# A change to a kernel

A Trainium2 kernel in raw Bass. Each change is traced through the code before it is run; then its result is given, and at the end why.

## The inputs

The reference program's inputs, by name, type and shape:

~~~text
x: float32 [4, 256, 256]
ctx_2048: float32 [4, 256, 256]
itok_BxS_13_99985: int32 [4, 256]
L0_attn_Wq: float32 [256, 256]
L0_attn_Wk: float32 [256, 256]
L0_attn_Wv: float32 [256, 256]
L0_attn_Wo: float32 [256, 256]
L0_xattn_gamma: float32 []
L0_ffn_w_up: float32 [512, 256]
L0_ffn_w_down: float32 [256, 512]
L1_attn_Wq: float32 [256, 32, 64]
L1_attn_bq: float32 [32, 64]
L1_attn_Wk: float32 [256, 8, 64]
L1_attn_bk: float32 [8, 64]
L1_attn_Wv: float32 [256, 8, 64]
L1_attn_bv: float32 [8, 64]
L1_attn_Wo: float32 [32, 64, 256]
L1_attn_bo: float32 [256]
L1_attn_sinks: float32 [32]
L1_ffn_gate_w: float32 [32, 256]
L1_ffn_Wg: float32 [32, 256, 96]
L1_ffn_Wu: float32 [32, 256, 96]
L1_ffn_Wd: float32 [32, 96, 256]
L1_ffn_cWg: float32 [16, 256, 128]
L1_ffn_cWu: float32 [16, 256, 128]
L1_ffn_cWd: float32 [16, 128, 256]
~~~

## The kernel

This version passes the check below. Parts that the changes do not touch are left out, as marked.

~~~python
import numpy as np
import concourse.bass as bass
from concourse import mybir
from contextlib import ExitStack
F32 = mybir.dt.float32
F32R = mybir.dt.float32r
BF16 = mybir.dt.bfloat16
U32 = mybir.dt.uint32
ALU = mybir.AluOpType
ACT = mybir.ActivationFunctionType
AX = mybir.AxisListType
B, S, D = 4, 256, 256
P = 128
NT = B * S // P
KD = D // P
# ... lines 16 to 20 left out
NE, INTER = 32, 96
NC, CINTER = 16, 128
TOPK = 4
# ... lines 24 to 27 left out
def need(eng, sem, value):
    if not (isinstance(value, int) and value <= 0):
        eng.wait_ge(sem, value)
# ... lines 31 to 34 left out
        self.eng, self.sem, self.n = eng, sem, 0
    def link(self, ins):
        self.n += 1
        ins.then_inc(self.sem, 1)
        self.eng.wait_ge(self.sem, self.n)
# ... lines 40 to 42 left out
    def sb(self, name, shape, dt=F32):
        return self.stack.enter_context(self.nc.sbuf_tensor(name, shape, dt))
    def ps(self, name, shape, dt=F32):
        return self.stack.enter_context(self.nc.psum_tensor(name, shape, dt))
    spent = []
    def sem(self, name):
        sem = self.nc.alloc_semaphore(name)
        if self.passing:
            Store.spent.append(sem)
        return sem
# ... lines 53 to 60 left out
def attention(nc, consts, name, units, stage_q, stage_k, stage_v, out_of, *, width, pairs, mask=None, causal=False,
              scale=1.0, sinks_of=None):
    NB = units // 2
    with ExitStack() as stack:
        st = Store(nc, stack)
# ... lines 66 to 92 left out
        normed = st.sem(name + "_normed")
        turned = st.sem(name + "_turned")
# ... lines 95 to 100 left out
        ident = consts["ident"]
        block = stack.enter_context(nc.Block())
# ... lines 103 to 119 left out
        def _(pool):
            pool.memset(Vs[:], 0.0).then_inc(cleared, 1)
            for w in range(2):
                stage_k(pool, KM[:, w], w, w, 0).then_inc(staged_k, 1)
            def norm(k, u):
                pool.wait_ge(recip, k + 1)
                p = Pr[:, u % 4, :, 0:keys(u)]
                pool.tensor_tensor(p, p, rd[:, u % 4, :].unsqueeze(2).to_broadcast([P, 4, keys(u)]),
                                   ALU.mult).then_inc(normed, 1)
            def rounds(I, last_round):
                for u in range(4):
                    k = 4 * I + u
                    if u % 2 == 1 and not last_round:
                        pool.wait_ge(scored, k + 1)
                        hold(pool, passed_p)
                        stage_k(pool, KM[:, u // 2], 2 * I + 2 + u // 2, u // 2,
                                I + 1).then_inc(staged_k, 1)
                    norm(k, u)
            rounds(0, False)
            with pool.Fori(1, NB - 1) as I:
                rounds(I, False)
            rounds(NB - 1, True)
        @block.tensor
        def _(pe):
            def body(k, u, I):
# ... lines 145 to 156 left out
                if lags(k, u, I, 3) and (current(I) or u < 3):
                    v = (u - 3) % 4
                    pe.wait_ge(normed, k - 2)
# ... lines 160 to 165 left out
                    last.then_inc(turned, 1)
# ... lines 167 to 186 left out
        def _(act):
            def body(k, u, I):
                if lags(k, u, I, 3) and (current(I) or u < 3):
                    v = (u - 3) % 4
                    act.wait_ge(turned, k - 2)
                    need(act, mixed, k - 4)
                    n = keys(v) // P
                    nc.scalar.activation(PT[:, v % 2, 0:2, 0:n, :], psT[:, 0:2, 0:n, :],
                                         ACT.Copy).then_inc(copied_a, 1)
# ... lines 196 to 201 left out
                if current(I):
# ... lines 203 to 205 left out
                    for h in range(4):
                        src = Sm[:, u % 2, h, 0:n] if mask is not None else psS[:, u % 2, h, 0:n]
                        last = nc.scalar.activation(Pr[:, u, h, 0:n], src, ACT.Exp,
                                                    bias=nm[:, u, h:h + 1], scale=scale,
# ... lines 210 to 215 left out
        def _(dve):
            for w in range(2):
                stage_q(Qs[:, w], w, w, 0).then_inc(staged_q, 1)
            def body(k, u, I):
# ... lines 220 to 234 left out
                if before:
                    dve.wait_ge(expd, k)
                    if sinks_of is not None:
                        nc.vector.tensor_tensor(den[:, v, :], den[:, v, :], es[:, v, :],
                                                ALU.add).then_inc(summed, 1)
# ... lines 240 to 253 left out
                if current(I) and sinks_of is not None:
                    dve.wait_ge(maxed, 2 * k + 2)
                    nc.vector.tensor_tensor(sk[:, u, :], nm[:, u, :], sinks, ALU.add).then_inc(shifted, 1)
                if lags(k, u, I, 3) and (current(I) or u < 3):
                    v = (u - 3) % 4
                    dve.wait_ge(turned, k - 2)
# ... lines 260 to 272 left out
class Norm:
    def __init__(self, nc, consts, st, name):
# ... lines 275 to 284 left out
        self.normed = st.sem(name + "_normed")
    def begin(self, dve):
        self.chain = Chain(dve, self.chain_sem)
    def stat(self, t, last=None):
# ... lines 289 to 299 left out
    def root(self, act):
        act.wait_ge(self.has_var, 1)
        self.nc.scalar.activation(self.std[:, :], self.mv[:, :, 1], ACT.Sqrt,
                                  bias=self.eps[:, 0:1]).then_inc(self.has_std, 1)
    def apply(self, dve, out):
        dve.wait_ge(self.has_std, 1)
        self.chain.link(self.nc.vector.reciprocal(self.rstd[:, :], self.std[:, :]))
        for t in range(NT):
            self.nc.vector.tensor_scalar(out[:, t, :], self.R[:, t, :], self.mv[:, t, 0:1],
                                         self.rstd[:, t:t + 1], ALU.subtract,
                                         ALU.mult).then_inc(self.normed, 1)
def staggered(stages):
    for time in range(NT + len(stages) - 1):
        for s in reversed(range(len(stages))):
            if 0 <= time - s < NT and stages[s] is not None:
                stages[s](time - s)
# ... lines 316 to 319 left out
        self.scale = st.sb("w_scale", [P, 2])
def project_0(nc, c, XT, W0, QT, KT, V, WU, WD, ternary, loads):
    with ExitStack() as stack:
        st = Store(nc, stack)
        ps = st.ps("p0_ps", [P, 8, 512])
# ... lines 325 to 337 left out
        block = stack.enter_context(nc.Block())
        jobs = [(a, half, n) for a in range(2) for half in range(KD) for n in range(2)]
        @block.tensor
        def _(pe):
            for i, (a, half, n) in enumerate(jobs):
                pe.wait_ge(loads["w0" + "qk"[a]], 16)
                pe.wait_ge(loads["xT%d" % n], 16)
# ... lines 345 to 361 left out
            nc.tensor.matmul(ps[:, 0, 0:2], c["ones"], wabs[:, :], start=True, stop=True).then_inc(w_mean, 1)
# ... lines 363 to 393 left out
        def _(pool):
            for i, (a, half, n) in enumerate(jobs):
                pool.wait_ge(rot, 2 * (i + 1))
                out = (QT, KT)[a].rearrange("p (b h) s -> p b h s", h=KD)[:, 2 * n:2 * n + 2, half, :]
                pool.tensor_tensor(out, T1[:, i % 2, :].rearrange("p (b s) -> p b s", b=2),
                                   T2[:, i % 2, :].rearrange("p (b s) -> p b s", b=2),
                                   ALU.add).then_inc(roped, 1)
        @block.scalar
        def _(act):
            for t in range(NT):
                act.wait_ge(v_made, t + 1)
                out = V.rearrange("p (b g) k c -> p b g k c", g=4)[:, t // 2, :, t % 2, :]
                nc.scalar.activation(out, ps[:, 4 + t % 4, 0:D].rearrange("p (g c) -> p g c", g=4),
                                     ACT.Copy).then_inc(v_kept, 1)
def output_norm(nc, c, name, X, product, tiles_in=None):
    with ExitStack() as stack:
        st = Store(nc, stack)
        ps = st.ps(name + "_ps", [P, 4, 512])
        ln = Norm(nc, c, st, name)
        made = st.sem(name + "_made")
        taken = st.sem(name + "_taken")
        block = stack.enter_context(nc.Block())
        @block.tensor
        def _(pe):
            for t in range(NT):
                need(pe, taken, t - 3)
                product(pe, ps[:, t % 4, 0:D], t).then_inc(made, 1)
        @block.vector
        def _(dve):
            ln.begin(dve)
            for t in range(NT):
                dve.wait_ge(made, t + 1)
                nc.vector.tensor_tensor(ln.R[:, t, :], ps[:, t % 4, 0:D], X[:, t, :],
                                        ALU.add).then_inc(taken, 1)
                dve.wait_ge(taken, t + 1)
                ln.stat(t)
            ln.apply(dve, X)
        @block.scalar
        def _(act):
            ln.root(act)
def cross_norm(nc, c, X, Y, gamma):
    with ExitStack() as stack:
        st = Store(nc, stack)
        ln = Norm(nc, c, st, "lx")
        block = stack.enter_context(nc.Block())
        @block.vector
        def _(dve):
            ln.begin(dve)
            for t in range(NT):
                last = nc.vector.scalar_tensor_tensor(
                    out=ln.R[:, t, :], in0=Y[:, t, :], scalar=gamma[:, 0:1], in1=X[:, t, :],
                    op0=ALU.mult, op1=ALU.add)
            ln.chain.link(last)
            ln.stats_of(range(NT))
            ln.apply(dve, X)
        @block.scalar
        def _(act):
            ln.root(act)
def feed_forward_0(nc, c, X, HAD, ternary, loads):
    with ExitStack() as stack:
        st = Store(nc, stack)
        TU, TD, wsc = ternary.TU, ternary.TD, ternary.scale
        xt = st.sb("ff_xt", [P, KD, P])
# ... lines 457 to 471 left out
        sc = st.sb("ff_sc", [P, 2, NT])
        dq = st.sb("ff_dq", [P, 2, NT])
        psX = st.ps("ff_psX", [P, 512])
# ... lines 475 to 481 left out
        ln = Norm(nc, c, st, "ff")
# ... lines 483 to 485 left out
        ident, identb = c["ident"], c["identb"]
# ... lines 487 to 493 left out
        block = stack.enter_context(nc.Block())
        @block.tensor
        def _(pe):
            pe.wait_ge(loads["had"], 16)
            def x_turn(t):
# ... lines 499 to 502 left out
                last.then_inc(s["xT"], 1)
            def rotate(t):
                pe.wait_ge(s["xt"], t + 1)
# ... lines 506 to 544 left out
            def down(t):
# ... lines 546 to 550 left out
                last.then_inc(s["down"], 1)
# ... lines 552 to 554 left out
        def _(act):
            def keep_xt(t):
                act.wait_ge(s["xT"], t + 1)
                need(act, s["rot"], t)
                nc.scalar.activation(xt[:, :, :], psX[:, 0:D].rearrange("p (k t) -> p k t", k=KD),
                                     ACT.Copy).then_inc(s["xt"], 1)
            def round1(t):
                act.wait_ge(s["q1"], t + 1)
                need(act, s["q1T"], t)
                nc.scalar.activation(q1b[:, :], q1[:, :], ACT.Copy, bias=-MAGIC).then_inc(s["q1b"], 1)
            def keep_q1(t):
                act.wait_ge(s["q1T"], t + 1)
                need(act, s["up"], t)
                nc.scalar.activation(q1T[:, :, :], psQ[:, 0:D].rearrange("p (k t) -> p k t", k=KD),
                                     ACT.Copy).then_inc(s["q1Tc"], 1)
            def relu(t):
                act.wait_ge(s["up"], t + 1)
                nc.scalar.activation(hr[:, :], psU[:, :], ACT.Relu,
                                     scale=dq[:, 0, t:t + 1]).then_inc(s["hr"], 1)
# ... lines 574 to 576 left out
            def keep_h(t):
                act.wait_ge(s["hT"], t + 1)
                need(act, s["rot2"], t)
                nc.scalar.activation(hT[:, :, :], psH[:, :, :], ACT.Copy).then_inc(s["hTc"], 1)
            def keep_rot2(t):
                act.wait_ge(s["rot2"], t + 1)
                need(act, s["mixed"], t - 1)
                nc.scalar.activation(z[:, t % 2], psR2.rearrange("p (b n) -> p b n", b=4),
                                     ACT.Copy).then_inc(s["rot2c"], 1)
            def round2(t):
                act.wait_ge(s["q2"], t + 1)
                need(act, s["q2T"], t)
                nc.scalar.activation(q2b[:, :], q2[:, :], ACT.Copy, bias=-MAGIC).then_inc(s["q2b"], 1)
            def keep_q2(t):
                act.wait_ge(s["q2T"], t + 1)
                need(act, s["down"], t)
                nc.scalar.activation(q2T[:, :, :], psQ2[:, 0:I0].rearrange("p (k t) -> p k t", k=4),
                                     ACT.Copy).then_inc(s["q2Tc"], 1)
# ... lines 595 to 598 left out
        def _(pool):
            link = Chain(pool, s["pool"]).link
            def mix(t):
                pool.wait_ge(s["rot2c"], t + 1)
                need(pool, s["mixed"], t)
                r = t % 2
                pool.tensor_tensor(half[:, 0::2, :], z[:, r, 0::2, :], z[:, r, 1::2, :], ALU.add)
                link(pool.tensor_tensor(half[:, 1::2, :], z[:, r, 0::2, :], z[:, r, 1::2, :], ALU.subtract))
                need(pool, s["q2"], t - 1)
                pool.tensor_tensor(full[:, r, 0:2, :], half[:, 0:2, :], half[:, 2:4, :], ALU.add)
                pool.tensor_tensor(full[:, r, 2:4, :], half[:, 0:2, :], half[:, 2:4, :],
                                   ALU.subtract).then_inc(s["mixed"], 1)
            for t in range(NT):
                mix(t)
        @block.vector
        def _(dve):
            ln.begin(dve)
            link = ln.chain.link
            def quantise(jobs):
# ... lines 618 to 633 left out
                each(lambda i, t, src, out, norm, done: nc.vector.tensor_scalar(
                    out, out, -127.0, MAGIC, ALU.max, ALU.add).then_inc(s[done], 1))
# ... lines 636 to 647 left out
            def take(t):
                dve.wait_ge(s["down"], t + 1)
                nc.vector.scalar_tensor_tensor(out=ln.R[:, t, :], in0=psY[:, 0:D],
                                               scalar=dq[:, 1, t:t + 1], in1=X[:, t, :],
                                               op0=ALU.mult, op1=ALU.add).then_inc(s["taken"], 1)
                dve.wait_ge(s["taken"], t + 1)
# ... lines 654 to 659 left out
def project_1(nc, c, X, W1, BIAS, QT, KT, V, loads):
    CH = (NQ1 + 2 * NKV1) // 512
    with ExitStack() as stack:
        st = Store(nc, stack)
        xt = st.sb("p1_xt", [P, 2, KD, P])
# ... lines 665 to 668 left out
        ps = st.ps("p1_ps", [P, 2, 512])
        psX = st.ps("p1_psX", [P, 512])
        psT = st.ps("p1_psT", [P, 2, 2, 512])
        xT = st.sem("p1_xT")
# ... lines 673 to 678 left out
        turned = st.sem("p1_turned")
        kept = st.sem("p1_kept")
        block = stack.enter_context(nc.Block())
# ... lines 682 to 686 left out
        def _(pe):
            pe.wait_ge(loads["w1"], 16)
            def turn_x(t):
# ... lines 690 to 693 left out
                last.then_inc(xT, 1)
            def turn(r):
                t, ch = rotary[r]
                pe.wait_ge(roped, r + 1)
                need(pe, kept, r - 1)
                for j in range(4 if ch < 4 else 8):
                    last = nc.tensor.transpose(psT[:, r % 2, j // 4, (j % 4) * P:(j % 4 + 1) * P],
                                               qr[:, r % 2, j * P:(j + 1) * P], c["ident"][:, :])
                last.then_inc(turned, 1)
# ... lines 703 to 722 left out
        def _(act):
            def keep_x(t):
                act.wait_ge(xT, t + 1)
                need(act, made, (t - 1) * CH)
                nc.scalar.activation(xt[:, t % 2, :, :], psX[:, 0:D].rearrange("p (k t) -> p k t", k=KD),
                                     ACT.Copy).then_inc(xk, 1)
            keep_x(0)
            for r, (t, ch) in enumerate(rotary):
                if ch == 2 and t + 1 < NT:
                    keep_x(t + 1)
                act.wait_ge(turned, r + 1)
                at = slice((t % 2) * P, (t % 2 + 1) * P)
# ... lines 735 to 746 left out
        def _(dve):
            def sum_up(r):
# ... lines 749 to 751 left out
                need(dve, turned, r - 1)
                if ch < 4:
                    nc.vector.tensor_tensor(qr[:, r % 2, 0:512], T1[:, r % 2, :], T2[:, r % 2, :],
                                            ALU.add).then_inc(roped, 1)
                else:
                    dup = qr[:, r % 2, :].rearrange("p (v a d) -> p v a d", v=HKV, a=2)
                    for a in range(2):
                        last = nc.vector.tensor_tensor(
                            dup[:, :, a, :], T1[:, r % 2, :].rearrange("p (v d) -> p v d", v=HKV),
                            T2[:, r % 2, :].rearrange("p (v d) -> p v d", v=HKV), ALU.add)
                    last.then_inc(roped, 1)
            dve.wait_ge(loads["bias1"], 16)
            for i, (t, ch) in enumerate(chunks):
                dve.wait_ge(made, i + 1)
                if ch == CH - 1:
                    out = V.rearrange("p (v b) k d -> p v b k d", b=B)[:, :, t // 2, t % 2, :]
                    nc.vector.tensor_tensor(out, ps[:, i % 2, :].rearrange("p (v d) -> p v d", v=HKV),
                                            BIAS[:, ch * 512:(ch + 1) * 512].rearrange("p (v d) -> p v d", v=HKV),
                                            ALU.add).then_inc(biased, 1)
# ... lines 771 to 773 left out
                nc.vector.tensor_tensor(qs[:, r % 2, :], ps[:, i % 2, :], BIAS[:, ch * 512:(ch + 1) * 512],
                                        ALU.add).then_inc(biased, 1)
# ... lines 776 to 788 left out
        def _(pool):
            for i, (t, ch) in enumerate(chunks):
                if (t, ch) not in seq:
                    continue
                r = seq[(t, ch)]
                pool.wait_ge(biased, i + 1)
                need(pool, roped, r - 1)
                pool.tensor_tensor(T1[:, r % 2, :].rearrange("p (h d) -> p h d", h=8),
# ... lines 797 to 803 stand in the diff
        tf = st.sb("te_tf", [P, NT])
        ge = st.sb("te_ge", [P, E + 1, NT])
        own = st.sb("te_own", [P, E, NT])
        xt = st.sb("te_xt", [P, KD, P])
        h = st.sb("te_h", [P, D])
        sg = st.sb("te_sg", [P, D])
        a = st.sb("te_a", [P, D])
        aT = st.sb("te_aT", [P, KD, P])
        psX = st.ps("te_psX", [P, 512])
# ... lines 813 to 821 stand in the diff
            def x_turn(t):
                need(pe, s["xt"], t)
                for k in range(KD):
                    last = nc.tensor.transpose(psX[:, k * P:(k + 1) * P],
                                               X[:, t, k * P:(k + 1) * P], c["ident"][:, :])
                last.then_inc(s["xT"], 1)
            def by_experts(ps, left):
                for j in range(E // 2):
                    for k in range(KD):
                        last = nc.tensor.matmul(ps[:, 2 * j:2 * j + 2, :], left[:, k, :],
                                                CT[:, 2 * j:2 * j + 2, k, :],
                                                start=(k == 0), stop=(k == KD - 1))
                return last
            def up(t):
                pe.wait_ge(s["xt"], t + 1)
                need(pe, s["picked"], t)
                by_experts(psH, xt).then_inc(s["h"], 1)
            def a_turn(t):
                pe.wait_ge(s["a"], t + 1)
                need(pe, s["at"], t)
                for k in range(KD):
                    last = nc.tensor.transpose(psA[:, k * P:(k + 1) * P], a[:, k * P:(k + 1) * P],
                                               c["ident"][:, :])
                last.then_inc(s["aT"], 1)
            def down(t):
                pe.wait_ge(s["at"], t + 1)
# ... lines 848 to 853 stand in the diff
                act.wait_ge(s["xT"], t + 1)
                need(act, s["h"], t)
                nc.scalar.activation(xt[:, :, :], psX[:, 0:D].rearrange("p (k t) -> p k t", k=KD),
                                     ACT.Copy).then_inc(s["xt"], 1)
            def silu(t):
                act.wait_ge(s["picked"], t + 1)
                need(act, s["a"], t)
                nc.scalar.activation(sg[:, :], h[:, :], ACT.Silu).then_inc(s["sg"], 1)
            def keep_a(t):
                act.wait_ge(s["aT"], t + 1)
                need(act, s["down"], t)
                nc.scalar.activation(aT[:, :, :], psA[:, 0:D].rearrange("p (k t) -> p k t", k=KD),
# ... lines 866 to 871 stand in the diff
            link = ln.chain.link
            dve.wait_ge(loads["tok"], 16)
            link(nc.vector.tensor_copy(tf[:, :], TOK[:, :]))
            link(nc.vector.memset(ge[:, 0, :], 1.0))
            link(nc.vector.memset(ge[:, E, :], 0.0))
            for e in range(1, E):
                link(nc.vector.tensor_scalar(ge[:, e, :], tf[:, :], 3125.0 * e, None, ALU.is_ge))
            link(nc.vector.tensor_tensor(own[:, :, :], ge[:, 0:E, :], ge[:, 1:E + 1, :], ALU.subtract))
            def own_of(out, ps, t, start, done):
                for e in range(E):
                    if e == 0 and start is None:
                        last = nc.vector.tensor_scalar(out, ps[:, e, :], own[:, e, t:t + 1], None, ALU.mult)
                    else:
                        last = nc.vector.scalar_tensor_tensor(out=out, in0=ps[:, e, :], scalar=own[:, e, t:t + 1],
                                                              in1=start if e == 0 else out,
                                                              op0=ALU.mult, op1=ALU.add)
# ... lines 888 to 891 left out
            def gated(t):
                dve.wait_ge(s["h"], t + 1)
                own_of(h[:, :], psH, t, None, s["picked"])
                dve.wait_ge(s["sg"], t + 1)
                need(dve, s["aT"], t)
                nc.vector.tensor_tensor(a[:, :], h[:, :], sg[:, :], ALU.mult).then_inc(s["a"], 1)
            def take(t):
                dve.wait_ge(s["down"], t + 1)
                own_of(ln.R[:, t, :], psY, t, X[:, t, :], s["taken"])
# ... lines 901 to 918 stand in the diff
        ones = st.sb("ro_ones", [P, P], BF16)
        full = st.sb("ro_full", [P, NE])
        ends = st.sb("ro_ends", [P, 2, NE + NE // 2])
        first = st.sb("ro_first", [P, NE])
        slot = st.sb("ro_slot", [P, NT, NE])
        pos = st.sb("ro_pos", [P, PAIRS])
        tile = st.sb("ro_tile", [P, PAIRS])
        place = st.sb("ro_place", [P, PAIRS])
        in_tile = st.sb("ro_in_tile", [P, PAIRS, NTILE], F32R)
        in_place = st.sb("ro_in_place", [P, PAIRS, P], F32R)
        number = st.sb("ro_number", [P, NTILE])
# ... lines 930 to 965 stand in the diff
                nc.tensor.matmul(psN[:, 0:NE], ones[:, :], chosen[:, t, :], start=(t == 0), stop=(t == NT - 1))
            nc.tensor.matmul(psR[:, 0:NT * NE], before[:, :], chosen.rearrange("p t e -> p (t e)"),
                             start=True, stop=False)
            for t in range(NT - 1):
                later = NT - 1 - t
                last = nc.tensor.matmul(psR[:, (t + 1) * NE:NT * NE], ones[:, :],
                                        chosen[:, t, :].unsqueeze(1).to_broadcast([P, later, NE]),
                                        start=False, stop=(t == NT - 2))
            last.then_inc(s["ranked"], 1)
            pe.wait_ge(s["owned"], 1)
            for n in range(2):
                last = nc.tensor.matmul(psN[0:1, (n + 1) * P:(n + 1) * P + NTILE], owner[:, n:n + 1],
                                        c["ident"][0:NTILE, 0:NTILE], start=True, stop=True)
            last.then_inc(s["rowed"], 1)
            for i in range(PAIRS):
                if i % NT == 0:
                    pe.wait_ge(s["numbered"], i // NT + 1)
                    pe.wait_ge(s["placed"], i // NT + 1)
                last = nc.tensor.matmul(psP[:, 0:NTILE], in_place[:, i, :], in_tile[:, i, :],
                                        start=(i == 0), stop=(i == PAIRS - 1))
# ... lines 986 to 1006 stand in the diff
                which = slice(k * NT, (k + 1) * NT)
                pool.wait_ge(s["located"], k + 1)
                pool.tensor_tensor(in_tile[:, which, :], in_tile[:, which, :].bitcast(F32),
                                   c["pairs"][:, which].unsqueeze(2).to_broadcast([P, NT, NTILE]),
                                   ALU.mult).then_inc(s["numbered"], 1)
        @block.vector
        def _(dve):
            link = Chain(dve, s["dve"]).link
            nc.vector.memset(tiles.owner[:, :], 0)
# ... lines 1016 to 1022 stand in the diff
                last = nc.vector.max(top[:, t, :], sc[:, t, :])
            link(last)
            for t in range(NT):
                last = nc.vector.max_index(idx[:, t, :], top[:, t, :], sc[:, t, :])
            link(last)
            link(nc.vector.tensor_copy(idf[:, :, :], idx[:, :, :]))
            link(nc.vector.tensor_tensor(
# ... lines 1030 to 1039 stand in the diff
            link(nc.vector.tensor_scalar(full[:, :], full[:, :], MAGIC, MAGIC, ALU.add, ALU.subtract))
            pad = NE // 2
            link(nc.vector.tensor_copy(ends[:, 0, pad:], full[:, :]))
            a, step = 0, 1
            while step < NE:
                link(nc.vector.tensor_tensor(ends[:, 1 - a, pad:], ends[:, a, pad:],
                                             ends[:, a, pad - step:pad + NE - step], ALU.add))
                a, step = 1 - a, 2 * step
# ... lines 1048 to 1050 left out
            link(nc.vector.tensor_tensor(slot[:, :, :], psR[:, 0:NT * NE].rearrange("p (t e) -> p t e", t=NT),
                                         first[:, :].unsqueeze(1).to_broadcast([P, NT, NE]), ALU.add))
            link(nc.vector.tensor_tensor(picked[:, :, :, :], sel[:, :, :, :],
                                         slot[:, :, :].unsqueeze(1).to_broadcast([P, TOPK, NT, NE]), ALU.mult))
            link(nc.vector.tensor_reduce(pos[:, :], picked.rearrange("p k t e -> p (k t) e"), AX.X, ALU.add))
            link(nc.vector.tensor_scalar(over[:, :], end[0:NTILE, :], c["pairs"][0:NTILE, 0:1], None, ALU.is_lt))
            nc.vector.tensor_reduce(owner[:, 1:2], over.rearrange("p (c g) -> p c g", g=2)[:, :, 1], AX.X, ALU.add)
            nc.vector.tensor_reduce(owner[:, 0:1], over[:, :], AX.X, ALU.add).then_inc(s["owned"], 1)
            link(nc.vector.tensor_scalar(tile[:, :], pos[:, :], 1.0 / P, -(P - 1) / (2.0 * P), ALU.mult, ALU.add))
            link(nc.vector.tensor_scalar(tile[:, :], tile[:, :], MAGIC, MAGIC, ALU.add, ALU.subtract))
            link(nc.vector.scalar_tensor_tensor(out=place[:, :], in0=tile[:, :], scalar=-float(P), in1=pos[:, :],
                                                op0=ALU.mult, op1=ALU.add))
            for k in range(TOPK):
                which = slice(k * NT, (k + 1) * NT)
                for out, width, of, done in ((in_tile, NTILE, tile, "located"), (in_place, P, place, "placed")):
# ... lines 1066 to 1069 left out
            dve.wait_ge(s["rowed"], 1)
            nc.vector.tensor_scalar(tiles.owner[:, 4:4 + NTILE], psN[0:1, P:P + NTILE], NE - 1.0, None, ALU.min)
            nc.vector.tensor_scalar(tiles.chunk[:, 4:4 + NTILE], psN[0:1, 2 * P:2 * P + NTILE], NC - 1.0, None,
                                    ALU.min)
            dve.wait_ge(s["ordered"], 1)
            link(nc.vector.tensor_scalar(empty[:, :], psP[:, 0:NTILE], 0.0, c["past"][:, 0:1],
                                         ALU.is_equal, ALU.mult))
            link(nc.vector.scalar_tensor_tensor(out=number[:, :], in0=psP[:, 0:NTILE], scalar=-1.0,
                                                in1=empty[:, :], op0=ALU.add, op1=ALU.add))
            target = tiles.index[:, LAG:LAG + NTILE, 1]
            link(nc.vector.tensor_copy(target, number[:, :]))
            nc.vector.tensor_scalar(tiles.index[:, 0:NTILE, 0], target, NT * P - 1, None, ALU.bitwise_and)
class Weights:
    def __init__(self, st):
        self.w_in = st.sb("w_in", [P, NE * KD, 2 * INTER])
        self.c_in = st.sb("c_in", [P, NC * KD, 2 * CINTER])
        self.w_out = st.sb("w_out", [P, NE, D])
        self.c_out = st.sb("c_out", [P, NC, D])
LAG = 6
class Tiles:
    def __init__(self, st):
# ... lines 1091 to 1096 stand in the diff
        self.total = st.sb("ti_total", [P, NT])
def experts(nc, c, tiles, W, rows, pairs, loads):
    NB = NTILE // 4
    with ExitStack() as stack:
        st = Store(nc, stack)
        xg = st.sb("ex_xg", [P, 4, D])
        xt = st.sb("ex_xt", [P, 2, KD, P])
        sg = st.sb("ex_sg", [P, 2, INTER + CINTER])
        a = st.sb("ex_a", [P, 2, 2, P])
        aT = st.sb("ex_aT", [P, 2, 2, P])
        y = st.sb("ex_y", [P, 4, D])
        index = st.sb("ex_index", [P, 4, 2], U32)
        picked = st.sb("ex_picked", [P, TOPK, NT, NE])
        psX = st.ps("ex_psX", [P, 2, 512])
        psG = st.ps("ex_psG", [P, 2, 512])
        psA = st.ps("ex_psA", [P, 2, 512])
# ... lines 1113 to 1121 left out
        block = stack.enter_context(nc.Block())
# ... lines 1123 to 1136 left out
        def _(pool):
# ... lines 1138 to 1140 left out
            def aim(n, K, J):
# ... lines 1142 to 1145 left out
                pool.tensor_copy(index[:, 2 * n:2 * n + 2, :],
                                 tiles.index[:, bass.ds(K + 2 * n, 2), :]).then_inc(s["aimed"], 1)
# ... lines 1148 to 1240 left out
        def _(act):
            def body(k, u, I):
                now = lagging(k, u, I, 0)
                if now:
                    act.wait_ge(s["xturned"], k + 1)
                    need(act, s["hidden"], k - 1)
                    nc.scalar.activation(xt[:, u % 2], psX[:, u % 2, 0:D].rearrange("p (k t) -> p k t", k=KD),
                                         ACT.Copy).then_inc(s["xcopied"], 1)
# ... lines 1249 to 1257 left out
                if three:
# ... lines 1259 to 1261 left out
                    nc.scalar.activation(y[:, v, :], psD[:, v % 2, 0:D], ACT.Copy).then_inc(s["ycopied"], 1)
# ... lines 1263 to 1294 left out
def combine(nc, c, X, tiles, pairs, out):
    with ExitStack() as stack:
        st = Store(nc, stack)
        ln = Norm(nc, c, st, "co")
# ... lines 1299 to 1308 left out
        block = stack.enter_context(nc.Block())
        @block.sync
        def _(sp):
            for t in range(0, NT):
                sp.dma_start(G[:, t], view[t]).then_inc(came[t], 16)
            for n in range(2):
                sp.wait_ge(ln.normed, 4 * n + 4)
                sp.dma_start(out[4 * n:4 * n + 4].rearrange("t p d -> p t d"),
                             Z[:, 4 * n:4 * n + 4, :]).then_inc(written, 16)
            sp.wait_ge(written, 32)
        @block.scalar
        def _(act):
            for t in by_pool:
                act.wait_ge(came[t], 16)
                for k in range(TOPK):
                    last = nc.scalar.activation(G[:, t, k, :], G[:, t, k, :], ACT.Copy,
                                                scale=tiles.weight[:, k, t:t + 1])
                last.then_inc(scaled, 1)
            ln.root(act)
        @block.gpsimd
        def _(pool):
            link = Chain(pool, order).link
            for n, t in enumerate(by_pool):
                pool.wait_ge(scaled, n + 1)
                for k in range(TOPK):
                    last = pool.tensor_tensor(ln.R[:, t, :], X[:, t, :] if k == 0 else ln.R[:, t, :],
                                              G[:, t, k, :], ALU.add)
                    if k < TOPK - 1:
                        link(last)
                last.then_inc(summed, 1)
        @block.vector
        def _(dve):
            ln.begin(dve)
            for group in by_vector:
                for t in group:
                    dve.wait_ge(came[t], 16)
                for k in range(TOPK):
                    for t in group:
                        last = nc.vector.scalar_tensor_tensor(
                            out=ln.R[:, t, :], in0=G[:, t, k, :], scalar=tiles.weight[:, k, t:t + 1],
                            in1=X[:, t, :] if k == 0 else ln.R[:, t, :], op0=ALU.mult, op1=ALU.add)
                    ln.chain.link(last)
                for t in group:
                    ln.stat(t, last=False)
            for n, t in enumerate(by_pool):
                dve.wait_ge(summed, n + 1)
                ln.stat(t, last=(n == len(by_pool) - 1))
            ln.apply(dve, Z)
TABLE = dict(ident=P, ones=P, hm=8, hx=4, pm=2, slots=P, before=P, pairs=TOPK * NT, past=1, cos0=S, sin0=S, causal=2 * S, window=2 * S,
             cos1=2 * D1, sin1=2 * D1, eps=1)
def decoder(nc, x, xT, ctx, ctxT, tok, w0, wo0, gamma, wu, wd, had, w1, bias1, wo1, bo1, sinks, gate,
            w_in, w_out, c_in, c_out, table, out):
    stack = ExitStack()
    with stack:
        Store.spent.clear()
        top = Store(nc, stack, passing=False)
        X = top.sb("X", [P, NT, D])
        TB = top.sb("table", [P, sum(TABLE.values())])
        identb = top.sb("identb", [P, P], BF16)
        CT = top.sb("CT", [P, B, KD, D])
        TOK = top.sb("TOK", [P, NT], mybir.dt.int32)
        GM = top.sb("GM", [P, 1])
        loads = {n: top.sem("load_" + n) for n in (
            "x", "xT0", "xT1", "w0q", "w0k", "w0v", "consts", "ctx", "ctxT", "tok", "gamma", "wo0", "wff", "had", "w1",
            "bias1", "wo1", "sinks", "bo1", "gate", "w_in", "c_in", "w_out", "c_out")}
        rows = nc.dram_tensor("rows", (NT * P, D), F32, kind="Internal").ap()
        pairs = nc.dram_tensor("pairs", (TOPK * NT * P, D), F32, kind="Internal").ap()
        c, at = {}, 0
# ... lines 1377 to 1391 left out
        with ExitStack() as layer0:
# ... lines 1393 to 1399 left out
            with ExitStack() as attn0:
                a0 = Store(nc, attn0)
                XT = a0.sb("XT", [P, KD, B * S])
# ... lines 1403 to 1407 left out
                with nc.Block() as block:
                    @block.sync
                    def _(sp):
                        xTs = xT.rearrange("(k p) s -> p k s", p=P)
                        for n in range(2):
                            sp.dma_start(XT[:, :, n * 512:(n + 1) * 512],
                                         xTs[:, :, n * 512:(n + 1) * 512]).then_inc(loads["xT%d" % n], 16)
                        sp.dma_start(TB[:], table).then_inc(loads["consts"], 16)
                        sp.dma_start(X[:], x.rearrange("t p d -> p t d")).then_inc(loads["x"], 16)
                        sp.dma_start(WO0[:], wo0.rearrange("g p o -> p g o")).then_inc(loads["wo0"], 16)
                        sp.dma_start(WU[:], wu.rearrange("(k p) o -> p k o", p=P)).then_inc(loads["wff"], 16)
                        sp.dma_start(WD[:], wd.rearrange("(k p) o -> p k o", p=P)).then_inc(loads["wff"], 16)
                        sp.dma_start(HAD[:], had.rearrange("(k p) o -> p k o", p=P)).then_inc(loads["had"], 16)
                    @block.scalar
                    def _(act):
                        for n, m in (("q", slice(0, 2)), ("k", slice(2, 4)), ("v", slice(4, 5))):
                            act.dma_start(W0[:, m], w0[m].rearrange("m (k p) o -> p m k o", p=P)
                                          ).then_inc(loads["w0" + n], 16)
                        act.dma_start(CTX[:], ctx.rearrange("t p d -> p t d")).then_inc(loads["ctx"], 16)
                        act.dma_start(CT[:], ctxT.rearrange("b (k p) s -> p (b k) s", p=P)).then_inc(loads["ctxT"], 16)
                        act.dma_start(TOK[:], tok).then_inc(loads["tok"], 16)
                        act.dma_start(GM[:], gamma.to_broadcast([P, 1])).then_inc(loads["gamma"], 16)
                        act.dma_start(W1[:], w1.rearrange("(k p) o -> p k o", p=P)).then_inc(loads["w1"], 16)
                        act.dma_start(SK[:], sinks.to_broadcast([P, H1])).then_inc(loads["sinks"], 16)
                        act.dma_start(BO1[:], bo1.to_broadcast([P, D])).then_inc(loads["bo1"], 16)
# ... lines 1433 to 1453 left out
                    def _(dve):
                        dve.wait_ge(loads["x"], 16)
                        nc.vector.tensor_copy(identb[:], c["ident"])
                output_norm(nc, c, "o0", X, product0)
            with ExitStack() as attnx:
# ... lines 1459 to 1470 left out
                attention(nc, c, "ax", 8, stage_qx, stage_kx, stage_vx,
                          lambda w, half: Y[:, w, half * P:(half + 1) * P], width=32, pairs=False,
                          scale=INV_SQRT32)
                with nc.Block() as block:
                    @block.vector
                    def _(dve):
                        dve.wait_ge(loads["gamma"], 16)
# ... lines 1478 to 1480 left out
        with ExitStack() as layer1:
# ... lines 1482 to 1486 left out
            with ExitStack() as proj1:
                BIAS = Store(nc, proj1).sb("BIAS", [P, NQ1 + 2 * NKV1])
                with nc.Block() as block:
                    @block.sync
                    def _(sp):
                        sp.dma_start(BIAS[:], bias1.to_broadcast([P, NQ1 + 2 * NKV1])).then_inc(loads["bias1"], 16)
                project_1(nc, c, X, W1, BIAS, QT1, KT1, V1, loads)
            with nc.Block() as block:
                @block.sync
                def _(sp):
                    sp.dma_start(WO1, wo1.rearrange("(v p) o -> p v o", p=P)).then_inc(loads["wo1"], 16)
                @block.vector
                def _(dve):
                    dve.wait_ge(loads["sinks"], 16)
                    nc.vector.tensor_scalar(NSK[:], SK[:], -1.0, None, ALU.mult)
# ... lines 1502 to 1505 left out
            def stage_v1(Vs, w, r, I):
                return nc.scalar.activation(Vs, V1[:, w, :, :], ACT.Copy)
            def sinks_of(w, r, I):
                at = bass.ds((I // 2) * 4, 4)
                return SK[:, at], NSK[:, at]
# ... lines 1511 to 1513 left out
            with nc.Block() as block:
                @block.vector
                def _(dve):
                    dve.wait_ge(loads["bo1"], 16)
                    for t in range(NT):
                        nc.vector.tensor_tensor(X[:, t, :], X[:, t, :], BO1[:], ALU.add)
# ... lines 1520 to 1529 left out
        tiles = Tiles(top)
        with ExitStack() as moe:
            m = Store(nc, moe)
            W = Weights(m)
            GW = m.sb("GW", [P, KD, NE])
            with nc.Block() as block:
                @block.sync
                def _(sp):
                    sp.dma_start(GW[:], gate.rearrange("(k p) e -> p k e", p=P)).then_inc(loads["gate"], 16)
                    sp.dma_start(W.w_in[:], w_in).then_inc(loads["w_in"], 16)
# ... lines 1540 to 1547 stand in the diff
INV_SQRT32 = float(np.float32(1.0) / np.sqrt(np.float32(32.0)))
def constants():
    f = np.float32
    part = np.arange(P)
    inv0 = f(1.0) / f(10000.0) ** (np.arange(0, DK0, 2, dtype=f) / f(DK0))
    ang0 = np.outer(np.arange(S, dtype=f), inv0).astype(f)
    row = (part % DK0) // 2
    sign = np.where(part % 2 == 0, -1.0, 1.0).astype(f)[:, None]
# ... lines 1556 to 1562 left out
    values = dict(
        ident=np.eye(P), ones=np.ones((P, P)), hm=part[:, None] // DK0 == np.arange(8),
# ... lines 1565 to 1575 left out
def arrays_of(inputs):
# ... lines 1577 to 1585 left out
    return dict(
        x=x.reshape(NT, P, D), xT=x.reshape(B * S, D).T, ctx=ctx.reshape(NT, P, D),
# ... lines 1588 to 1612 left out
~~~

## The check

Each version is built for the chip and then run in the instruction-level simulator with its race detector on. The run must end, and the outputs must be finite and agree with the reference within bounds. A version can fail by a data race, a semaphore race, a deadlock, NaN or inf, wrong values, a read of memory that it has not written, or a refusal by the build. The simulator fills memory that was never written with NaN and refuses most reads of bytes that still belong to an earlier tile.

## Change 1, to the kernel above

~~~diff
--- before.py
+++ after.py
@@ -797,7 +797,7 @@
                                    qs[:, r % 2, :].rearrange("p (h d) -> p h d", h=8),
                                    c["cos1"][:, t % 2, :].unsqueeze(1).to_broadcast([P, 8, D1]),
                                    ALU.mult).then_inc(cosd, 1)
-def token_experts(nc, c, X, CT, TOK, loads):
+def token_experts(nc, c, X, CT, TOK, GW, tiles, loads, rows):
     with ExitStack() as stack:
         st = Store(nc, stack)
         E = B
@@ -813,9 +813,20 @@
         psH = st.ps("te_psH", [P, E, D])
         psA = st.ps("te_psA", [P, 512])
         psY = st.ps("te_psY", [P, E, D])
+        psL = st.ps("te_psL", [P, 512])
+        turned = (psX, psA)
+        zT = st.sb("te_zT", [P, 2, KD, P])
+        warm = st.sb("te_warm", [P, 1])
         ln = Norm(nc, c, st, "te")
-        s = {n: st.sem("te_" + n) for n in ("xT", "xt", "h", "picked", "sg", "a", "aT", "at", "down", "taken")}
+        s = {n: st.sem("te_" + n) for n in ("xT", "xt", "h", "picked", "sg", "a", "aT", "at", "down", "taken",
+                                           "zT", "zt", "logits")}
+        in_rows = st.sem("te_in_rows")
         block = stack.enter_context(nc.Block())
+        @block.sync
+        def _(sp):
+            sp.wait_ge(ln.normed, NT)
+            sp.dma_start(rows.rearrange("(t p) d -> p t d", p=P), X[:]).then_inc(in_rows, 16)
+            sp.wait_ge(in_rows, 16)
         @block.tensor
         def _(pe):
             pe.wait_ge(loads["ctxT"], 16)
@@ -848,6 +859,22 @@
                 need(pe, s["taken"], t)
                 by_experts(psY, aT).then_inc(s["down"], 1)
             staggered([x_turn, up, a_turn, down])
+            def z_turn(t):
+                pe.wait_ge(ln.normed, t + 1)
+                need(pe, s["zt"], t - 1)
+                for k in range(KD):
+                    last = nc.tensor.transpose(turned[t % 2][:, k * P:(k + 1) * P],
+                                               X[:, t, k * P:(k + 1) * P], c["ident"][:, :])
+                last.then_inc(s["zT"], 1)
+            def logit(t):
+                pe.wait_ge(s["zt"], t + 1)
+                if t == 0:
+                    pe.wait_ge(loads["gate"], 16)
+                for k in range(KD):
+                    last = nc.tensor.matmul(psL[:, t * NE:(t + 1) * NE], zT[:, t % 2, k, :], GW[:, k, :],
+                                            start=(k == 0), stop=(k == KD - 1))
+                last.then_inc(s["logits"], 1)
+            staggered([z_turn, None, logit])
         @block.scalar
         def _(act):
             def keep_xt(t):
@@ -866,6 +893,16 @@
                                      ACT.Copy).then_inc(s["at"], 1)
             staggered([keep_xt, silu, keep_a])
             ln.root(act)
+            nc.scalar.activation(warm[:, :], c["ones"][:, 0:1], ACT.Exp)
+            for t in range(NT):
+                act.wait_ge(s["zT"], t + 1)
+                need(act, s["logits"], t - 1)
+                nc.scalar.activation(zT[:, t % 2], turned[t % 2][:, 0:D].rearrange("p (k t) -> p k t", k=KD),
+                                     ACT.Copy).then_inc(s["zt"], 1)
+            act.wait_ge(s["logits"], NT)
+            nc.scalar.activation(tiles.sc[:, :, :], psL[:, 0:NT * NE].rearrange("p (t e) -> p t e", t=NT),
+                                 ACT.Exp, scale=-1.0)
+            nc.scalar.activation(tiles.lg[:, :, :], psL[:, 0:NT * NE].rearrange("p (t e) -> p t e", t=NT), ACT.Copy)
         @block.vector
         def _(dve):
             ln.begin(dve)
@@ -901,18 +938,16 @@
                 ln.stat(t)
             staggered([None, gated, None, take])
             ln.apply(dve, X)
-def route(nc, c, X, GW, tiles, loads, rows):
+def route(nc, c, tiles):
     with ExitStack() as stack:
         st = Store(nc, stack)
         PAIRS = TOPK * NT
-        XT = st.sb("ro_XT", [P, 2, KD, P])
-        lg = st.sb("ro_lg", [P, NT, NE])
         nmx = st.sb("ro_nmx", [P, NT])
-        sc = st.sb("ro_sc", [P, NT, NE])
+        picks = st.sb("ro_picks", [P, NT, NE])
         top = st.sb("ro_top", [P, NT, 8])
         idx = st.sb("ro_idx", [P, NT, 8], U32)
         idf = st.sb("ro_idf", [P, NT, 8])
-        ex, sel = tiles.ex, tiles.sel
+        lg, sc, ex, sel = tiles.lg, tiles.sc, tiles.ex, tiles.sel
         picked = st.sb("ro_picked", [P, TOPK, NT, NE])
         chosen = st.sb("ro_chosen", [P, NT, NE], BF16)
         before = st.sb("ro_before", [P, P], BF16)
@@ -930,36 +965,15 @@
         empty = st.sb("ro_empty", [P, NTILE])
         over = st.sb("ro_over", [NTILE, NE])
         owner = st.sb("ro_owner", [NTILE, 2])
-        psX = st.ps("ro_psX", [P, 2, 512])
-        psL = st.ps("ro_psL", [P, 512])
         psR = st.ps("ro_psR", [P, 512])
         psN = st.ps("ro_psN", [P, 512])
         psP = st.ps("ro_psP", [P, 512])
         s = {n: st.sem("ro_" + n) for n in (
-            "xT", "xt", "logits", "shift", "exped", "dve", "bf16", "chosen", "ranked", "located",
-            "numbered", "owned", "rowed", "placed", "ordered", "rows")}
+            "shift", "dve", "bf16", "chosen", "ranked", "located", "numbered", "owned", "rowed", "placed",
+            "ordered")}
         block = stack.enter_context(nc.Block())
-        @block.sync
-        def _(sp):
-            sp.dma_start(rows.rearrange("(t p) d -> p t d", p=P), X[:]).then_inc(s["rows"], 16)
-            sp.wait_ge(s["rows"], 16)
         @block.tensor
         def _(pe):
-            def turn(t):
-                need(pe, s["xt"], t - 1)
-                for k in range(KD):
-                    last = nc.tensor.transpose(psX[:, t % 2, k * P:(k + 1) * P],
-                                               X[:, t, k * P:(k + 1) * P], c["ident"][:, :])
-                last.then_inc(s["xT"], 1)
-            def logit(t):
-                pe.wait_ge(s["xt"], t + 1)
-                if t == 0:
-                    pe.wait_ge(loads["gate"], 16)
-                for k in range(KD):
-                    last = nc.tensor.matmul(psL[:, t * NE:(t + 1) * NE], XT[:, t % 2, k, :], GW[:, k, :],
-                                            start=(k == 0), stop=(k == KD - 1))
-                last.then_inc(s["logits"], 1)
-            staggered([turn, None, logit])
             pe.wait_ge(s["bf16"], 1)
             pe.wait_ge(s["chosen"], 1)
             for t in range(NT):
@@ -986,21 +1000,11 @@
             last.then_inc(s["ordered"], 1)
         @block.scalar
         def _(act):
-            nc.scalar.activation(nmx[:, :], c["ones"][:, 0:NT], ACT.Exp)
             nc.scalar.activation(before[:, :], c["before"], ACT.Copy)
             nc.scalar.activation(ones[:, :], c["ones"], ACT.Copy).then_inc(s["bf16"], 1)
-            for t in range(NT):
-                act.wait_ge(s["xT"], t + 1)
-                need(act, s["logits"], t - 1)
-                nc.scalar.activation(XT[:, t % 2], psX[:, t % 2, 0:D].rearrange("p (k t) -> p k t", k=KD),
-                                     ACT.Copy).then_inc(s["xt"], 1)
-            act.wait_ge(s["logits"], NT)
-            nc.scalar.activation(sc[:, :, :], psL[:, 0:NT * NE].rearrange("p (t e) -> p t e", t=NT),
-                                 ACT.Exp, scale=-1.0).then_inc(s["exped"], 1)
             act.wait_ge(s["shift"], 1)
             for t in range(NT):
-                last = nc.scalar.activation(ex[:, t, :], lg[:, t, :], ACT.Exp, bias=nmx[:, t:t + 1])
-            last.then_inc(s["exped"], 1)
+                nc.scalar.activation(ex[:, t, :], lg[:, t, :], ACT.Exp, bias=nmx[:, t:t + 1])
         @block.gpsimd
         def _(pool):
             for k in range(TOPK):
@@ -1016,7 +1020,6 @@
             nc.vector.memset(tiles.chunk[:, :], 0)
             nc.vector.memset(tiles.index[:, :, :], 0)
             link(nc.vector.memset(ends[:, :, :], 0.0))
-            dve.wait_ge(s["exped"], 1)
             link(nc.vector.tensor_scalar(sc[:, :, :], sc[:, :, :], 1.0, None, ALU.add))
             link(nc.vector.reciprocal(sc[:, :, :], sc[:, :, :]))
             for t in range(NT):
@@ -1030,10 +1033,8 @@
                 sel[:, :, :, :], c["slots"][:, 0:NE].unsqueeze(1).unsqueeze(1).to_broadcast([P, TOPK, NT, NE]),
                 idf[:, :, 0:TOPK].rearrange("p t k -> p k t").unsqueeze(3).to_broadcast([P, TOPK, NT, NE]),
                 ALU.is_equal))
-            link(nc.vector.tensor_reduce(lg[:, :, :], sel.rearrange("p k t e -> p t e k"), AX.X, ALU.add))
-            nc.vector.tensor_copy(chosen[:, :, :], lg[:, :, :]).then_inc(s["chosen"], 1)
-            dve.wait_ge(s["chosen"], 1)
-            link(nc.vector.tensor_copy(lg[:, :, :], psL[:, 0:NT * NE].rearrange("p (t e) -> p t e", t=NT)))
+            link(nc.vector.tensor_reduce(picks[:, :, :], sel.rearrange("p k t e -> p t e k"), AX.X, ALU.add))
+            nc.vector.tensor_copy(chosen[:, :, :], picks[:, :, :]).then_inc(s["chosen"], 1)
             nc.vector.tensor_reduce(nmx[:, :], lg[:, :, :], AX.X, ALU.max, negate=True).then_inc(s["shift"], 1)
             dve.wait_ge(s["ranked"], 1)
             link(nc.vector.tensor_scalar(full[:, :], psN[:, 0:NE], 1.0 / P, (P - 1) / (2.0 * P), ALU.mult, ALU.add))
@@ -1091,6 +1092,8 @@
         self.owner = st.sb("ti_owner", [1, NTILE + 8], mybir.dt.int32)
         self.chunk = st.sb("ti_chunk", [1, NTILE + 8], mybir.dt.int32)
         self.index = st.sb("ti_index", [P, NTILE + 8, 2], U32)
+        self.lg = st.sb("ti_lg", [P, NT, NE])
+        self.sc = st.sb("ti_sc", [P, NT, NE])
         self.ex = st.sb("ti_ex", [P, NT, NE])
         self.sel = st.sb("ti_sel", [P, TOPK, NT, NE])
         self.weight = st.sb("ti_weight", [P, TOPK, NT])
@@ -1540,8 +1543,8 @@
                     sp.dma_start(W.c_in[:], c_in).then_inc(loads["c_in"], 16)
                     sp.dma_start(W.w_out[0:INTER], w_out).then_inc(loads["w_out"], 16)
                     sp.dma_start(W.c_out[:], c_out).then_inc(loads["c_out"], 16)
-            token_experts(nc, c, X, CT, TOK, loads)
-            route(nc, c, X, GW, tiles, loads, rows)
+            token_experts(nc, c, X, CT, TOK, GW, tiles, loads, rows)
+            route(nc, c, tiles)
             experts(nc, c, tiles, W, rows, pairs, loads)
         combine(nc, c, X, tiles, pairs, out)
 RSQRT512 = float(np.float32(1.0) / np.sqrt(np.float32(512.0)))
~~~

### Trace

1. The diff, in order.
- `token_experts` gains `GW, tiles, rows`.
- New in it: PSUM `te_psL`, the tuple `turned = (psX, psA)`, SBUF `te_zT` and `te_warm`, semaphores `te_zT`, `te_zt`, `te_logits`, `te_in_rows`.
- A sync stream stores X to `rows` after `ln.normed` reaches 8.
- PE adds `z_turn` and `logit`.
- ACT adds a warm Exp, eight copies into `zT`, then an Exp into `tiles.sc` and a Copy into `tiles.lg`.
- `route` loses X, GW, loads, rows, the sync stream, the transposes, the logits, two PSUM tensors, five semaphores and the wait on `exped`. It gains `ro_picks`.
- DVE in `route` writes `picks` instead of `lg` and no longer copies from `psL`.
- `Tiles` gains `lg` and `sc`. The two calls are rewritten.

2. PSUM in `token_experts`. psX takes 1 bank; psH [P,4,256] fp32 is 4096 B, 2 banks; psA 1; psY 2; psL 1. That makes 7 of 8. `Norm` is also used by `cross_norm`, which names no PSUM; its left-out lines 275-284 are not printed. `route` drops from 6 banks to 3.

3. SBUF. `w_in` is 32·2·192·4 = 49152 B, `c_in` 32768, `w_out` 32768, `c_out` 16384: 128 KiB held throughout. `token_experts` grows by 2048 (`zT`), a few bytes (`warm`) and 2048 (`tiles.lg`, `tiles.sc`). `route` changes by -2048 -1024 -1024 (XT, lg, sc) +1024 (picks) +2048, so it shrinks by 1 KiB. `route` holds `in_place` (32·128·4 = 16 KiB), `picked` (4 KiB), `in_tile` and more, well above the roughly 17 KiB of `token_experts` with `ln.R`. `experts` prints about 20 KiB plus the new 2 KiB, also below `route`. The peak phase does not grow.

4. Can `z_turn` overwrite psX or psA while the old use is alive? The last `x_turn(7)` fills psX and `keep_xt(7)` reads it, raising `xt` to 8. PE passed `pe.wait_ge(s["xt"], 8)` in `up(7)`. For psA, `keep_a(7)` raises `at` to 8, and PE waited on that in `down(7)`. Both waits precede `z_turn(0)` on the PE queue.

5. Is X ready? `apply` on DVE writes `X[:, t, :]` with `.then_inc(self.normed, 1)` on the write itself. `z_turn(t)` waits for `t + 1`. While PE reads tile 0, DVE may write tile 1: disjoint bytes. X is not written again in this function.

6. The double buffer, by hand.
- `staggered([z_turn, None, logit])` issues z0, z1, then logit 0, z2, logit 1, z3, up to logit 5, z7, logit 6, logit 7.
- z0 and z1 need `zt` ≥ -1 and 0, skipped by `need`. ACT copy 0 waits `zT` ≥ 1, fills `zT[:,0]`, `zt` = 1. Copy 1 likewise makes it 2.
- logit 0 waits `zt` ≥ 1. z2 reuses psX and needs `zt` ≥ 1, which says copy 0 finished reading psX.
- Copy 2 reuses `zT[:,0]` and waits `logits` ≥ 1, raised on logit 0's last matmul.
- Middle trip: z5 reuses psA and needs `zt` ≥ 4, so copy 3 is done. Copy 5 needs `logits` ≥ 4, so logit 3 is done.
- End: z7 needs `zt` ≥ 6. Copy 7 needs `logits` ≥ 6, that is logits 0 to 5, issued before z7. Logit 7 needs `zt` = 8.
No wait looks forward, and each semaphore has one incrementing engine. When ACT reads one of psX and psA, PE may write the other or psL: different banks.

7. Could the whole chain close a cycle? `z_turn(0)` waits on DVE `apply`, which waits `has_std` from `ln.root(act)`. ACT reaches root after `keep_a(7)` and waits `has_var`, which rests on DVE's `take(7)` after `down(7)`. `down(7)` precedes `z_turn(0)` on PE. ACT's new copies follow root. No cycle.

8. Accumulation in psL. Each t writes 32 columns with start on k = 0 and stop on k = 1, and the groups follow one another. The Trainium skill's PSUM page says a start clears the bits of the whole bank but not the data. Group t is finished when t+1 starts, so nothing is lost. Columns reach 256, inside the bank.

9. Final ACT reads. `act.wait_ge(s["logits"], NT)` precedes both reads of psL, so PE has no write left in that bank. Both readers are ACT, writing distinct tensors. Scale and operand forms are legal: PSUM in, SBUF fp32 out. `warm` is written and never read.

10. GW and `loads["gate"]`. The DMA into GW is issued in the block before, and `pe.wait_ge(loads["gate"], 16)` stands before logit 0. It is the only transfer shown on that semaphore.

11. The rows store. SP waits `ln.normed` ≥ 8, so all X writes are complete, and the DMA only reads X beside PE's reads. `sp.wait_ge(in_rows, 16)` is the full DMA count, so the data has landed before SP leaves the block. `experts` reads `rows` two blocks later.

12. Now the hand-over without a semaphore: `tiles.sc` and `tiles.lg` end on ACT with no increment, and DVE in `route` touches `sc` with its wait on `exped` removed. What orders it? The end of `nc.Block()`. The Trainium skill does not describe that boundary. The printed kernel needs it to complete the engines' work: the last write to `tiles.index` has no increment and is read by Pool in `experts`. The new writes cross the same kind of boundary. ACT's queue is also strict FIFO. That leaves a small residue only.

13. `route` on DVE. `sc` gets add 1, then reciprocal, each linked. The reduction into `picks` is linked, then the copy into `chosen` increments `chosen`. The removed `dve.wait_ge(s["chosen"], 1)` guarded overwriting `lg` after that copy read it; now nothing overwrites `picks`, so the guard has no object. `nmx` is reduced from `lg`, which holds the raw logits as the old psL copy did, and raises `shift`.

14. `route` on ACT. It waits `shift` ≥ 1 and reads `lg` and `nmx`. The dropped early Exp write into `nmx` removes one writer. `ex` loses its increment; its readers are in the next block. Does a left-out line still use `s["exped"]`, `loads` or `X`? Lines 1048-1050 and 1066-1069 are not shown; their surroundings concern `first`, `in_tile` and `in_place`.

15. Semaphores: four added in one function, five removed in the other; names differ from the existing `te_` ones. A tensor and a semaphore sharing a name, as with `te_zT`, already occurs with `te_xt`. `Tiles(top)` is built before the calls, so `tiles.lg` exists.

16. Weighing: no fault found. The riskiest new access is DVE's in-place update of `tiles.sc` in `route` after ACT's unsignalled Exp, closed by the block's end, after `act.wait_ge(s["logits"], NT)`. Next is the reuse of psX and psA, closed by `need(pe, s["zt"], t - 1)`. The forecast is a pass.

Verdict before the run: it passes the check (chance of passing: 90 in 100).

### Result

The version passed the check.

## Why change 1 passed

A near version failed with a data race:

~~~text
PsumBankConflict: PSUM bank conflict (core 0): Activation READ(te_psL) and the earlier DVE READ(te_psL) both use PSUM bank 6, partitions 0-31, and nothing orders them: the earlier instruction is DVE instruction #1977 and engine Activation is only synchronized with DVE instructions through #1976.
Prior Instruction I-6350 : DVE TensorCopy wait:S[te_logits]>=8 out=[dt.float32@ti_lg_set:[[256, 128], [1, 256]]] in=[dt.float32@te_psL_set:[[512, 128], [1, 256]]] 
Current Instruction I-6129 : ACT Activation wait:S[te_logits]>=8 out=[dt.float32@ti_sc_set:[[256, 128], [1, 256]]] in=[dt.float32@te_psL_set:[[512, 128], [1, 256]], 0, -1, 0] func=ActivationFunctionType.Exp 
~~~

From that version to this one:

~~~diff
--- before.py
+++ after.py
@@ -903,4 +903,5 @@
             nc.scalar.activation(tiles.sc[:, :, :], psL[:, 0:NT * NE].rearrange("p (t e) -> p t e", t=NT),
                                  ACT.Exp, scale=-1.0)
+            nc.scalar.activation(tiles.lg[:, :, :], psL[:, 0:NT * NE].rearrange("p (t e) -> p t e", t=NT), ACT.Copy)
         @block.vector
         def _(dve):
@@ -938,6 +939,4 @@
             staggered([None, gated, None, take])
             ln.apply(dve, X)
-            dve.wait_ge(s["logits"], NT)
-            nc.vector.tensor_copy(tiles.lg[:, :, :], psL[:, 0:NT * NE].rearrange("p (t e) -> p t e", t=NT))
 def route(nc, c, tiles):
     with ExitStack() as stack:
~~~

The easiest place to break is psL after the logits are finished. Two results are taken from it, `tiles.sc` by Exp and `tiles.lg` by Copy, and both read the same bank.

The near version took `tiles.lg` on DVE with `dve.wait_ge(s["logits"], NT)`. Its Exp on Activation waited for the same value, as both printed instructions show with `te_logits]>=8`. That wait orders each reader after PE but does not order the readers against each other. The message names the pair, both in bank 6, with DVE known to Activation only through #1976 while the copy is #1977.

This version deletes the DVE copy and issues `nc.scalar.activation(tiles.lg[:, :, :], ...)` directly after the Exp. Both reads are now on one engine, behind `act.wait_ge(s["logits"], NT)`. PE writes nothing to psL after that count.

The rule is that two engines may not access one bank and quadrant at once, reads against reads included. It comes from the message and from the Trainium skill's PSUM page, which measured a ScalarE read with a VectorE read raising the error on trn2. The passing version itself was not run on a chip.

During the loop, `need(pe, s["zt"], t - 1)` and `need(act, s["logits"], t - 1)` keep psX, psA and zT from early reuse.

The trace in hindsight. The forecast was right. Step 9 decided it: it put both psL readers on ACT behind the count of 8, though it did not say that a reader on another engine would collide. Step 16 ranked the `tiles.sc` hand-over first and never listed the two psL reads as the main risk.



Step 12 rested on the passing kernel's use of the block boundary. The pass settles that hand-over for the simulator. Step 14 left open whether unseen lines still use `exped`; the build settles that. Its placing of the readers of `ex`, and step 7's link from `take(7)` to `has_var`, rested on left-out lines. In step 3 the roughly 17 KiB includes unseen `Norm` tensors, so it is partly a guess.

To carry over. When a PSUM evacuation is added or moved, list every engine that reads that bank and ask what orders those engines against each other, since a shared wait on the matmul's semaphore does not. Two reads of one bank and quadrant from ScalarE and VectorE already conflict.
